# A change to a kernel

A Trainium2 kernel in raw Bass for eight cores. Each change is traced through the code before it is run; then its result is given, and at the end why.

## The inputs

From the reference program:

~~~python
kernel_name = 'mk_xattn_ffn_d1_seqx_r4_cef4a8'
~~~

The reference program's inputs, by name, type and shape, before any split over the cores:

~~~text
x: float32 [16, 256, 512]
ctx_2048: float32 [16, 256, 512]
L0_xattn_Wq: float32 [256, 256]
L0_xattn_bq: float32 [256]
L0_xattn_Wk: float32 [256, 256]
L0_xattn_bk: float32 [256]
L0_xattn_Wv: float32 [256, 256]
L0_xattn_bv: float32 [256]
L0_xattn_Wo: float32 [256, 256]
L0_xattn_bo: float32 [256]
L0_ffn_A: float32 [8, 64, 512]
L0_ffn_B: float32 [8, 512, 64]
L0_ffn_Wr: float32 [8, 512]
L0_ffn_br: float32 [8]
~~~

## The kernel

This version passes the check below. Parts that the changes do not touch are left out, as marked.

~~~python
from contextlib import ExitStack
import concourse.bass as bass
from concourse import mybir
F32 = mybir.dt.float32
F32R = mybir.dt.float32r
ALU = mybir.AluOpType
ACT = mybir.ActivationFunctionType
X_AXIS = mybir.AxisListType.X
P = 128
CORES = 8
ALL_BATCHES, C, T = 16, 256, 512
BATCHES = ALL_BATCHES // CORES
HEADS, KC = 16, 16
SCALE = float(KC) ** -0.5
E, R, D = 8, 64, 512
EPS = 1e-5
CH = C // P
DCH = D // P
# ... lines 19 to 26 stand in the diff
TURN_EVERY = UNITS // QUADS
WARM_UPS = 3
PAIRS = HEADS // 2
HALF = P // 2
PARTS = 3
# ... lines 32 to 38 stand in the diff
    "side": [("q1", 0), ("q1", 1), ("v0", 1), ("v1", 1), ("out0", 0), ("out1", 0), ("x_turn0", 0), ("x_turn1", 0),
             ("hidden0", 0), ("hidden_turn1", 0), ("y1", 0)],
    "s2_bank0": [("k0", 0), ("v0", 0), ("q0", 1), ("x_turn0", 1), ("hidden_turn0", 1)],
    "s2_bank1": [("q0", 0), ("v1", 0), ("x_turn1", 1), ("hidden_turn1", 1)],
    "s2_bank2": [("k1", 0), ("k0", 1), ("logits0", 1), ("y1_end", 1)],
    "s1_bank0": [("logits0", 0), ("hidden1", 0), ("y0", 0), ("y0", 1)],
    "pv_bank": [("k1", 1), ("logits1", 1)],
    "s1_bank1": [("max7", 0), ("out0", 1), ("hidden0", 1), ("y1", 1)],
    "s1_bank2": [("logits1", 0), ("hidden_turn0", 0), ("out1", 1), ("hidden1", 1)],
}
PROJECTIONS = [["k0", "q0", "k1", "q1"], ["k0", "q0", "k1", "q1"]]
STEPS_ALL = BATCHES * STEPS
# ... lines 51 to 79 stand in the diff
        bank = unit % S2_BANKS if unit < LAST_UNITS else (unit - LAST_UNITS) % (S2_BANKS + 1)
        places.append(bank)
        free.append(last.get(bank))
        last[bank] = unit
    return places, free
S2_PLACE, S2_FREE = s2_places()
def stand_alone(eng, sem):
    eng.sem_inc(sem, 1)
def xattn_experts(nc, x, ctx_in, wq_t, wk_t, wv_t, wo_t, bq, bk, bv, bo, a_t, b_t, wr_t, br, out):
    with ExitStack() as stack:
        def sb(name, shape, dt=F32):
            return stack.enter_context(nc.sbuf_tensor(name, shape, dt))
# ... lines 92 to 95 left out
        def split(name, shape):
            return sb(f"{name}_hi", shape, F32R), sb(f"{name}_lo", shape, F32R)
        wq_raw = sb("wq_raw", [P, CH, C])
        wk_raw = sb("wk_raw", [P, CH, C])
        wq = sb("wq", [P, CH, C])
        wk = sb("wk", [P, CH, C])
        wv = sb("wv", [P, CH, C])
        wo = sb("wo", [P, CH, C])
        bq_sb = sb("bq_sb", [P, CH])
        bk_sb = sb("bk_sb", [P, CH])
        bv_sb = sb("bv_sb", [P, C])
        bo_sb = sb("bo_sb", [P, CH])
# ... lines 108 to 114 stand in the diff
        minus_half = sb("minus_half", [P, CH])
        ctx = [sb(f"ctx{b}", [P, CH, T]) for b in range(BATCHES)]
        xn = [sb(f"xn{b}", [P, CH, T]) for b in range(BATCHES)]
        q_hi = sb("q_hi", [P, CH, T], F32R)
        q_lo = sb("q_lo", [P, CH, T], F32R)
        k_hi = sb("k_hi", [P, CH, T], F32R)
        second_qk = [sb(f"second_qk{n}", [P, T])[:, :] for n in range(2 * CH)]
        k_lo = sb("k_lo", [P, CH, T], F32R)
        q_stack = [sb(f"q_stack{b}", [P, PAIRS, T], F32R) for b in range(BATCHES)]
        k_stack = [sb(f"k_stack{b}", [P, PAIRS, T], F32R) for b in range(BATCHES)]
        neg_max = sb("neg_max", [P, QUADS, 2, 2 * PIECES])
# ... lines 126 to 128 left out
        v_ones = sb("v_ones", [P, QUADS, PIECES, V_ROW])
# ... lines 130 to 133 left out
        x2 = [part[:, :, :].bitcast(F32) for part in (q_hi, k_hi)]
        xn2 = hidden = sb("row_tiles", [P, CH, T])
        y_out = sb("y_out", [P, CH, T])
        xn2_t_parts = hidden_t_parts = split("turned_rows", [P, CH, DCH, P])
        stats1 = sb("stats1", [P, CH, 6])
        mean_var1 = sb("mean_var1", [P, CH, 2])
        var_eps1 = sb("var_eps1", [P, CH])
        rstd1 = sb("rstd1", [P, CH])
        minus_mean1 = sb("minus_mean1", [P, CH])
        shift1 = sb("shift1", [P, CH])
        stats2 = sb("stats2", [P, CH, 6])
# ... lines 145 to 150 stand in the diff
        exp_logit = sb("exp_logit", [P, CH, E])
        exp_sum = sb("exp_sum", [P, CH, 1])
        weight = sb("weight", [P, CH, 1])
        is_top = sb("is_top", [P, CH, E])
        top_rank = sb("top_rank", [P, CH, E])
        best_rank = sb("best_rank", [P, CH, 1])
        chosen = sb("chosen", [P, CH, E])
        gate = sb("gate", [P, CH, E])
        s1_bank = [bank(f"s1_bank{i}") for i in range(S1_BANKS)]
        s2_bank = [bank(f"s2_bank{i}") for i in range(S2_BANKS)]
# ... lines 161 to 166 left out
        bank_of = {turn: banks[name] for name, turns in BANK_TURNS.items() for turn in turns}
        for n in range(BATCHES * QUADS - 1):
            bank_of[f"max{n}", 0] = s1_bank[turn_slot(n) % S1_BANKS]
# ... lines 170 to 180 left out
        x_in = [[sem(f"x{b}_in{c}") for c in range(CH)] for b in range(BATCHES)]
        ctx_in_sem = [sem(f"ctx{b}_in") for b in range(BATCHES)]
        x_again_in = [sem(f"x{b}_again_in") for b in range(BATCHES)]
        weights_paired = sem("weights_paired")
        shift1_done = sem("shift1_done")
        weights_hi_done = sem("weights_hi_done")
        weights_lo_done = sem("weights_lo_done")
        stack_in = [sem(f"stack_in{c}") for c in range(CH)]
        max_rows_in = [sem(f"max_rows_in{q}") for q in range(QUADS)]
        out_stored = [sem(f"out_stored{t}") for t in range(CH)]
        s1_ready = sem("s1_ready")
        max_done = sem("max_done")
# ... lines 193 to 213 left out
        hidden_done = sem("hidden_done")
# ... lines 215 to 227 left out
        route_done = sem("route_done")
# ... lines 229 to 235 left out
        later_loads = [(wo[:, :, :], wo_t), (bo_sb[:, :], bo), (wr_raw[:, :, :], wr_t), (br_sb[:, :], br.rearrange("e o -> o e").partition_broadcast(P))]
# ... lines 237 to 240 left out
        def _(sp):
# ... lines 242 to 246 left out
            def stack_rows(name, b):
# ... lines 248 to 255 left out
                for n, part in zip(rows, (hi, hi, lo)):
                    if part is lo:
                        sp.wait_ge(qk_lo_done, projected(name, b))
                    sp.dma_start(to[b][n:P:4, 4 * c:4 * c + 4, :].bitcast(F32),
                                 part[:, c, :].bitcast(F32)).then_inc(stack_in[c], 16)
# ... lines 261 to 263 left out
            def stack_max(n):
                b, q = n // QUADS, n % QUADS
# ... lines 266 to 290 left out
            def load_later_weights():
                for to, src in later_loads:
                    sp.dma_start(to, src).then_inc(later_weights_in, 16)
                sp.wait_ge(qk_ready, projected("q1", 0))
# ... lines 295 to 297 left out
            def load_b():
                sp.wait_ge(qk_ready, projected("q1", 1))
# ... lines 300 to 312 left out
            stack_rows("k1", 1)
            stack_max(1)
            stack_rows("q1", 1)
            for b in range(BATCHES):
# ... lines 317 to 320 left out
            for n in range(4, BATCHES * QUADS):
# ... lines 322 to 327 left out
            sp.wait_ge(out_stored[0], 16 * BATCHES)
            sp.wait_ge(out_stored[1], 16 * (BATCHES + 1))
        @block.gpsimd
        def _(pool):
            nc.gpsimd.memset(ident[:, :], 0.0).then_inc(ident_set, 1)
            nc.gpsimd.memset(v_ones[:, :, :, :], 0.0).then_inc(ident_set, 1)
            for e in range(E):
                last = nc.gpsimd.memset(rank[:, :, e:e + 1], float(E - e))
            last.then_inc(ident_set, 1)
# ... lines 337 to 340 left out
            for q in range(QUADS):
                last = nc.gpsimd.memset(quad_v(q)[:, :, :, KC:KC + 1], 1.0)
            last.then_inc(ident_set, 1)
            pool.wait_ge(ident_set, 6)
            def bias_v(b, q):
# ... lines 346 to 348 left out
                if b * STEPS + (4 * q + 4 - STEPS) > 0:
                    pool.wait_ge(pv_done, b * STEPS + (4 * q + 4 - STEPS))
                stand_alone(pool, passed)
                bias = bv_sb[:, 64 * q:64 * q + 64].rearrange("p (i k) -> p i k", k=KC)
                nc.gpsimd.tensor_tensor(
                    quad_v(q)[:, :, :, 0:KC], v_plain[:, :, 64 * q:64 * q + 64].rearrange("p s (i k) -> p s i k", k=KC),
                    bias.unsqueeze(1).to_broadcast([P, PIECES, 4, KC]), ALU.add).then_inc(v_ones_done, 1)
# ... lines 356 to 361 left out
            def normalise(batch, q):
                pool.wait_ge(norm_done, batch * NORM + (QUAD_NORM[q] + 2))
                stand_alone(pool, passed)
                half = slice(KC * (q % 2), KC * (q % 2) + KC)
                nc.gpsimd.tensor_tensor(normed[:, :, half], turned[:, :, 0:KC],
                                        inv_sum[:, :, :].to_broadcast([P, BLOCKS, KC]), ALU.mult).then_inc(norm_done, 1)
            def layernorm2(batch, c):
                pool.wait_ge(rstd2_done, batch * 2 + (c + 1))
                nc.gpsimd.tensor_scalar(xn2[:, c, :], x2[batch][:, c, :], mean_var2[:, c, 0:1], rstd2[:, c:c + 1],
# ... lines 371 to 377 stand in the diff
                pool.wait_ge(weights_hi_done, n + 1)
                nc.gpsimd.tensor_tensor(parts[1][:, rows, :], raw[half][:, :, :], parts[0][:, rows, :],
                                        ALU.subtract).then_inc(weights_lo_done, 1)
            def root(b, stats, mean_var, var_eps, rstd, stats_sem, need, var_sem, var_count, rstd_sem):
                pool.wait_ge(stats_sem, need)
                stand_alone(pool, passed)
                nc.gpsimd.tensor_scalar(var_eps, mean_var, EPS, None, ALU.add).then_inc(var_sem, 1)
                pool.wait_ge(var_sem, var_count)
                nc.gpsimd.tensor_tensor(rstd, var_eps, minus_half[:, 0:rstd.shape[1]],
# ... lines 387 to 402 left out
            for q in range(QUADS):
# ... lines 404 to 406 left out
            split_router()
            for half in range(2):
                split_half(a_parts, a_raw, half, 1 + half)
            for q in range(2):
                normalise(0, q)
            for q in range(2):
                bias_v(1, q)
            normalise(0, 2)
# ... lines 415 to 417 left out
            normalise(0, 3)
# ... lines 419 to 422 left out
            normalise(1, 0)
# ... lines 424 to 426 left out
        def _(act):
            def exps(batch, step, i):
                act.wait_ge(s2_ready, batch * UNITS + (4 * step + i + 1))
                if i == 0:
                    if batch * STEPS + (step - 1) > 0:
                        act.wait_ge(pv_done, batch * STEPS + (step - 1))
                nc.scalar.activation(probs[:, step % 2, i ^ 1, :], s2_bank[S2_PLACE[batch * UNITS + 4 * step + i]][:, :], ACT.Exp,
                                     scale=SCALE).then_inc(exp_done, 1)
            def high_part(batch, name):
# ... lines 436 to 440 left out
                nc.scalar.activation(hi[:, chunk, :], bank_of[name, batch][:, :], ACT.Identity,
                                     bias=bias[:, chunk:chunk + 1]).then_inc(qk_hi_done, 1)
                if batch:
                    nc.scalar.activation(second_qk[n - 5], bank_of[name, batch][:, :], ACT.Identity,
                                         bias=bias[:, chunk:chunk + 1]).then_inc(qk_raw_done, 1)
            def v_out(batch, half):
# ... lines 447 to 449 left out
                nc.scalar.copy(v_plain[:, 2 * half:2 * half + 2, :].rearrange("p s c -> p (s c)"),
                               bank_of[f"v{half}", batch][:, :]).then_inc(v_plain_done, 1)
            def max_high(n):
                act.wait_ge(max_turned, n + 1)
                if n:
                    act.wait_ge(max_rows_in[(n - 1) % QUADS], 32 * ((n - 1) // QUADS + 1))
                nc.scalar.copy(max_rows[:, 0, :], bank_of[f"max{n}", 0][0:4 * PIECES, 0:P]).then_inc(max_hi_done, 1)
            def x_turn(batch, t):
# ... lines 458 to 460 left out
                nc.scalar.copy(xn2_t_parts[0][:, t, :, :].rearrange("p d r -> p (d r)"),
                               bank_of[f"x_turn{t}", batch][:, :]).then_inc(xn2_t_hi_done, 1)
            def hidden_turn(batch, t):
                act.wait_ge(hidden_turned, batch * 2 + (t + 1))
                act.wait_ge(hidden_ready, batch * 2 + (t + 1))
                nc.scalar.copy(hidden_t_parts[0][:, t, :, :].rearrange("p d r -> p (d r)"),
                               bank_of[f"hidden_turn{t}", batch][:, :]).then_inc(hidden_t_hi_done, 1)
            def layernorm1(c):
                act.wait_ge(shift1_done, 2)
                nc.scalar.activation(xn[1][:, c, :], xn[1][:, c, :], ACT.Identity, bias=shift1[:, c:c + 1],
                                     scale=rstd1[:, c:c + 1]).then_inc(xn_done, 1)
            def pair_heads(to, raw, kc):
                nc.scalar.copy(to[:, kc, :].rearrange("p (c a m) -> p c a m", c=CH, a=2),
                               raw[:, kc, :].rearrange("p (c m a) -> p c a m", c=CH, a=2)).then_inc(weights_paired, 1)
            def fill_rows(to, value, done):
                wide = to.shape[1] * T
                act.wait_ge(ident_set, 4)
                nc.scalar.activation(to.rearrange("p h t -> p (h t)"), minus_half[:, 0:1].to_broadcast([P, wide]),
# ... lines 479 to 490 stand in the diff
                    at = (g, i)
                    if at == ACT_AT["value_first"]:
                        v_out(0, 1)
                        fill_rows(q_stack[1][:, 4:8, :], 0.0, q_stack_set[CH])
                    for name in PROJECTIONS[1]:
                        if at == ACT_AT[name]:
                            high_part(1, name)
                    if at == ACT_AT["split_router"]:
                        split_router()
                    if at in ACT_AT["split_a"]:
                        split_half(a_parts, a_raw, ACT_AT["split_a"].index(at), a_in)
                    if at in ACT_AT["value_second"]:
                        v_out(1, ACT_AT["value_second"].index(at))
                    if at in ACT_AT["split_b"]:
# ... lines 505 to 518 stand in the diff
                    if unit == LAST_UNITS - 1:
                        logit_exp(0, 1)
                hidden_turn(0, 1)
            fill_rows(q_stack[0][:, 0:4, :], 0.0, q_stack_set[0])
            for n, (to, raw) in enumerate(((wk, wk_raw), (wq, wq_raw))):
                act.wait_ge(first_weights_in[n], 16)
                for kc in range(CH):
                    pair_heads(to, raw, kc)
            act.wait_ge(bk_in, 32)
            high_part(0, "k0")
# ... lines 529 to 536 left out
            for g in range(STEPS_ALL):
                step(g)
            tail()
            for t in range(CH):
                x_turn(1, t)
# ... lines 542 to 545 left out
        def _(dve):
            def set_keys(c):
                nc.vector.memset(k_stack[0][:, 4 * c:4 * c + 4, :].bitcast(F32), 1.0).then_inc(k_stack_set[c], 1)
            def row_max(batch, q, piece, i):
                unit = batch * UNITS + 16 * q + 4 * piece + i
                dve.wait_ge(s1_ready, unit + 1)
                nc.vector.tensor_reduce(neg_max[:, q, i % 2, PIECES * (i // 2) + piece:PIECES * (i // 2) + piece + 1],
                                        s1_bank[s1_slot(unit) % S1_BANKS][:, :], X_AXIS, ALU.max,
                                        negate=True).then_inc(max_done, 1)
            def max_low(n):
                dve.wait_ge(max_hi_done, n + 1)
                nc.vector.tensor_tensor(max_rows[:, 1, :], bank_of[f"max{n}", 0][0:4 * PIECES, 0:P], max_rows[:, 0, :],
                                        ALU.subtract).then_inc(max_lo_done, 1)
            def low_part(name):
# ... lines 560 to 562 left out
                nc.vector.scalar_tensor_tensor(
                    out=lo[:, chunk, :], in0=bank_of[name, 0][:, :], scalar=bias[:, chunk:chunk + 1],
                    in1=hi[:, chunk, :], op0=ALU.add, op1=ALU.subtract).then_inc(qk_lo_done, 1)
            def turn_quad(batch, q):
                first = batch * NORM + QUAD_NORM[q]
                if first > 0:
                    dve.wait_ge(norm_done, first)
                dve.wait_ge(pv_done, batch * STEPS + (4 * q + 4))
                nc.vector.transpose(turned[:, :, :].rearrange("p n k -> p (n k)"),
                                    pv_bank[:, :]).then_inc(norm_done, 1)
            def normalise(batch, q):
                first = batch * NORM + QUAD_NORM[q]
                dve.wait_ge(norm_done, first + 1)
                nc.vector.reciprocal(inv_sum[:, :, :], turned[:, :, KC:KC + 1]).then_inc(norm_done, 1)
                if batch == 0 or q == 0:
                    return
                dve.wait_ge(norm_done, first + 2)
                half = slice(KC * (q % 2), KC * (q % 2) + KC)
                nc.vector.tensor_tensor(normed[:, :, half], turned[:, :, 0:KC],
                                        inv_sum[:, :, :].to_broadcast([P, BLOCKS, KC]),
                                        ALU.mult).then_inc(norm_done, 1)
            def turn_back(batch, q):
# ... lines 585 to 588 left out
            def hidden_high():
                dve.wait_ge(hidden_turned, 1)
                dve.wait_ge(hidden_ready, 1)
                nc.vector.tensor_copy(hidden_t_parts[0][:, 0, :, :].rearrange("p d r -> p (d r)"),
                                      bank_of["hidden_turn0", 0][:, :]).then_inc(hidden_t_hi_done, 1)
            def turned_low(batch, parts, name, t, need_sem, need, done):
                dve.wait_ge(need_sem, need)
                hi, lo = (part[:, t, :, :].rearrange("p d r -> p (d r)") for part in parts)
                nc.vector.tensor_tensor(lo, bank_of[f"{name}{t}", batch][:, :], hi, ALU.subtract).then_inc(done, 1)
# ... lines 598 to 612 left out
            def residual(batch, c):
# ... lines 614 to 616 left out
                nc.vector.scalar_tensor_tensor(
                    out=x2[batch][:, c, :], in0=bank_of[f"out{c}", batch][:, :], scalar=bo_sb[:, c:c + 1],
                    in1=x2[batch][:, c, :], op0=ALU.add, op1=ALU.add).then_inc(x2_done, 1)
            def statistics2(batch, c):
                dve.wait_ge(x2_done, batch * 2 + (c + 1))
                statistics(c, x2[batch], stats2, stats2_done)
            def layernorm2(batch, c):
                dve.wait_ge(rstd2_done, batch * 2 + (c + 1))
                scale_rows(c, xn2, x2[batch], mean_var2, rstd2, xn2_done)
            def route_start(batch, t):
# ... lines 627 to 648 stand in the diff
                n = (batch * CH + t) * ROUTE
# ... lines 650 to 658 stand in the diff
            def gate_hidden(batch, t):
                dve.wait_ge(route_done, (batch * CH + (t + 1)) * ROUTE)
                dve.wait_ge(hidden_ready, batch * 2 + (t + 1))
                nc.vector.tensor_tensor(
                    hidden[:, t, :].rearrange("p (e r) -> p e r", e=E),
                    bank_of[f"hidden{t}", batch][:, :].rearrange("p (e r) -> p e r", e=E),
                    gate[:, t, :].unsqueeze(2).to_broadcast([P, E, R]), ALU.mult).then_inc(hidden_done, 1)
            def result(batch, t):
                dve.wait_ge(y_ready, batch * 2 + (t + 1))
                if batch > 0:
                    dve.wait_ge(out_stored[t], batch * 16)
                nc.vector.tensor_tensor(y_out[:, t, :], bank_of[f"y{t}", batch][:, :], x2[batch][:, t, :],
                                        ALU.add).then_inc(y_done, 1)
            def result_end():
                for half in range(2):
# ... lines 674 to 677 left out
                    nc.vector.tensor_tensor(y_out[:, 1, to], bank_of[("y1", "y1_end")[half], 1][:, to], x2[1][:, 1, to],
                                            ALU.add).then_inc(y_done, 1)
            def step(g):
                for i in range(4):
                    at = (g, i)
                    row_max(g // STEPS, g % STEPS // PIECES, g % PIECES, i)
                    if g % QUADS == 0 and g > 0 and i == 1:
                        max_low(g // QUADS - 1)
                    if at in DVE_AT["normalise"]:
                        n = DVE_AT["normalise"].index(at)
                        normalise(n // QUADS, n % QUADS)
                    if at in DVE_AT["turn_back"]:
                        n = DVE_AT["turn_back"][at]
                        turn_back(n // QUADS, n % QUADS)
                    if at in DVE_AT["residual"]:
                        residual(0, DVE_AT["residual"].index(at))
                    if at in DVE_AT["statistics2"]:
                        statistics2(0, DVE_AT["statistics2"].index(at))
                    if at in DVE_AT["aggregate2"]:
                        c = DVE_AT["aggregate2"].index(at)
                        mean_variance(0, c, stats2, mean_var2, stats2_done, 2 * c + 1)
                    if at in DVE_AT["x_turn"]:
                        t = DVE_AT["x_turn"].index(at)
                        turned_low(0, xn2_t_parts, "x_turn", t, xn2_t_hi_done, t + 1, xn2_t_lo_done)
                    if at in DVE_AT["turn"]:
                        n = DVE_AT["turn"].index(at)
                        turn_quad(n // QUADS, n % QUADS)
            def tail():
                max_low(BATCHES * QUADS - 1)
                route_start(0, 0)
# ... lines 708 to 717 stand in the diff
            def finish():
                turn_quad(1, 3)
                normalise(1, 3)
                turn_back(1, 3)
                turned_low(0, hidden_t_parts, "hidden_turn", 1, hidden_t_hi_done, 2, hidden_t_lo_done)
                residual(1, 0)
                statistics2(1, 0)
                mean_variance(1, 0, stats2, mean_var2, stats2_done, 1)
                residual(1, 1)
                layernorm2(1, 0)
                statistics2(1, 1)
                mean_variance(1, 1, stats2, mean_var2, stats2_done, 3)
                result(0, 0)
                turned_low(1, xn2_t_parts, "x_turn", 0, xn2_t_hi_done, 3, xn2_t_lo_done)
                layernorm2(1, 1)
                result(0, 1)
                turned_low(1, xn2_t_parts, "x_turn", 1, xn2_t_hi_done, 4, xn2_t_lo_done)
# ... lines 735 to 752 left out
            low_part("k0")
            low_part("q0")
            statistics1(1, 0)
            low_part("k1")
# ... lines 757 to 759 left out
            low_part("q1")
            for g in range(STEPS_ALL):
# ... lines 762 to 765 left out
        def _(pe):
# ... lines 767 to 770 left out
            def wait_for_slot(slot):
                last = slot - S1_BANKS
                turns = max(0, (last - 1) // (TURN_EVERY + 1))
                if turns and last == turn_slot(turns - 1):
                    pe.wait_ge(max_lo_done, turns)
                elif last >= 0:
                    pe.wait_ge(max_done, last - turns + 1)
            def scores_for_max(batch, s, i):
# ... lines 779 to 782 left out
                slot = s1_slot(batch * UNITS + 4 * s + i)
# ... lines 784 to 787 left out
            def scores_less_max(batch, s, i):
                q = s // PIECES
                if s % PIECES == 0 and i == 0:
                    pe.wait_ge(max_rows_in[q], batch * 32 + 32)
                    if batch == 0 and q == 0:
                        pe.wait_ge(v_plain_done, 2)
                        pe.wait_ge(qk_raw_done, 2)
                unit = batch * UNITS + 4 * s + i
                queries, keys, rows = operands(batch, s, i ^ 1)
                if S2_FREE[unit] is not None:
                    pe.wait_ge(exp_done, S2_FREE[unit] + 1)
                elif S2_PLACE[unit] == S2_BANKS:
                    pe.wait_ge(max_lo_done, BATCHES * QUADS)
                nc.tensor.matmul(s2_bank[S2_PLACE[unit]][:, :], keys[:, rows], queries,
                                 start=True, stop=True).then_inc(s2_ready, 1)
            def probs_times_v(batch, s):
                q, piece = s // PIECES, s % PIECES
                if piece == 0:
                    pe.wait_ge(v_ones_done, batch * 4 + (q + 1))
                    last = QUAD_NORM[q - 1] if q else QUAD_NORM[QUADS - 1] - NORM
                    if batch * NORM + (last + 1) > 0:
                        pe.wait_ge(norm_done, batch * NORM + (last + 1))
                    else:
                        pe.wait_ge(qk_raw_done, 3)
                pe.wait_ge(exp_done, batch * UNITS + (4 * s + 4))
                for i in range(4):
                    last = nc.tensor.matmul(pv_bank[32 * i:32 * i + 32, :], v_ones[:, q, piece, (KC + 1) * i:(KC + 1) * i + 32],
                                            probs[:, s % 2, i, :], start=piece == 0, stop=piece == PIECES - 1)
                last.then_inc(pv_done, 1)
            bank_free = {
                ("v0", 0): (qk_lo_done, 1), ("v1", 0): (qk_lo_done, 2), ("k0", 1): (qk_lo_done, 3),
                ("q0", 1): (v_plain_done, 1), ("q1", 1): (qk_lo_done, 4), ("v0", 1): (qk_raw_done, 4), ("v1", 1): (v_plain_done, 3),
# ... lines 820 to 827 stand in the diff
                ("logits0", 1): (exp_done, BATCHES * UNITS),
                ("y1_end", 1): (route_done, (2 * CH - 1) * ROUTE),
                ("logits1", 1): (norm_done, NORM + (QUAD_NORM[QUADS - 1] + 1)),
                ("hidden0", 1): (x2_done, 3), ("hidden1", 1): (x2_done, 4),
                ("hidden_turn0", 1): (xn2_t_lo_done, 3), ("hidden_turn1", 1): (xn2_t_lo_done, 4),
                ("y0", 1): (y_done, 1), ("y1", 1): (hidden_done, 3),
            }
            def wait_for_bank(name, batch):
                if (name, batch) in bank_free:
                    pe.wait_ge(*bank_free[name, batch])
            def products(chunks):
                return [(part, other, chunk) for part, other in ((0, 0), (0, 1), (1, 0)) for chunk in range(chunks)]
            def project(name, batch, weights, source, c, kc, columns):
                last = nc.tensor.matmul(bank_of[name, batch][:, columns], weights[:, kc, P * c:P * c + P],
                                        source[batch][:, kc, columns], start=kc == 0, stop=kc == CH - 1)
                if kc == CH - 1 and columns.stop == T:
                    last.then_inc(qk_ready, 1)
# ... lines 845 to 858 left out
            def value(batch, half, n, chunks):
# ... lines 860 to 864 left out
                for kc in chunks:
                    last = nc.tensor.matmul(bank_of[f"v{half}", batch][:, C * n:C * n + C], ctx[batch][:, kc, rows],
                                            wv[:, kc, :], start=kc == 0, stop=kc == CH - 1)
                if n == 1 and chunks[-1] == CH - 1:
                    last.then_inc(v_ready, 1)
            def output(batch, c, kc):
                if kc == 0:
                    wait_for_bank(f"out{c}", batch)
                    pe.wait_ge(later_weights_in, 16 * len(later_loads))
                pe.wait_ge(norm_done, batch * NORM + (QUAD_NORM[2 * kc + 1] + 4))
                last = nc.tensor.matmul(bank_of[f"out{c}", batch][:, :], wo[:, kc, P * c:P * c + P],
                                        heads[kc][:, :], start=kc == 0, stop=kc == 1)
                if kc == 1:
                    last.then_inc(out_ready, 1)
            def turn_max(n):
                if n < BATCHES * QUADS - 1:
# ... lines 881 to 883 left out
                pe.wait_ge(max_done, TURN_EVERY * (n + 1))
                nc.tensor.matmul(bank_of[f"max{n}", 0][0:4 * PIECES, 0:P],
                                 neg_max[:, n % QUADS, :, :].rearrange("p a k -> p (a k)"),
                                 ident[:, :], start=True, stop=True).then_inc(max_turned, 1)
            def turn_x(batch, t):
                wait_for_bank(f"x_turn{t}", batch)
                pe.wait_ge(xn2_done, batch * 2 + (t + 1))
                for d in range(DCH):
                    last = nc.tensor.transpose(bank_of[f"x_turn{t}", batch][:, P * d:P * d + P],
                                               xn2[:, t, P * d:P * d + P], ident[:, :])
                last.then_inc(x_turned, 1)
            def router(batch, t):
# ... lines 896 to 905 stand in the diff
                    wait_for_bank(f"hidden{t}", batch)
                    pe.wait_ge(weights_lo_done, 3)
                    pe.wait_ge(xn2_t_hi_done, batch * 2 + (t + 1))
                for n in range(3 * unit, 3 * unit + 3):
                    if n == 2 * DCH:
                        pe.wait_ge(xn2_t_lo_done, batch * 2 + (t + 1))
                    part, a_part, d = products(DCH)[n]
                    last = nc.tensor.matmul(bank_of[f"hidden{t}", batch][:, :], xn2_t_parts[part][:, t, d, :],
                                            a_parts[a_part][:, d, :], start=n == 0, stop=n == 11)
                if unit == 3:
                    last.then_inc(hidden_ready, 1)
            def turn_hidden(batch, t):
                wait_for_bank(f"hidden_turn{t}", batch)
                pe.wait_ge(hidden_done, batch * 2 + (t + 1))
                for d in range(DCH):
                    last = nc.tensor.transpose(bank_of[f"hidden_turn{t}", batch][:, P * d:P * d + P],
                                               hidden[:, t, P * d:P * d + P], ident[:, :])
                last.then_inc(hidden_turned, 1)
            def expert_out(batch, t, unit):
# ... lines 925 to 928 left out
                for n in range(2 * unit, 2 * unit + 2):
                    if n == 2 * DCH:
                        pe.wait_ge(hidden_t_lo_done, batch * 2 + (t + 1))
                    part, b_part, d = products(DCH)[n]
                    last = nc.tensor.matmul(bank_of[f"y{t}", batch][:, :], hidden_t_parts[part][:, t, d, :],
                                            b_parts[b_part][:, d, :], start=n == 0, stop=n == 11)
                if unit == 5:
                    last.then_inc(y_ready, 1)
            def expert_out_end(half):
# ... lines 938 to 942 left out
                for n in range(12):
                    part, b_part, d = products(DCH)[n]
                    last = nc.tensor.matmul(bank_of[name, 1][:, to], hidden_t_parts[part][:, 1, d, :],
                                            b_parts[b_part][:, d, to], start=n == 0, stop=n == 11)
                last.then_inc(y_ready, 1)
            def beside(g, half):
                at = (g, half)
                if g % QUADS == 0 and g > 0 and half == 0:
                    turn_max(g // QUADS - 1)
                for n in range(2):
                    if at == PE_AT["value_first"][n]:
# ... lines 954 to 957 left out
                        if at == PE_AT[f"key{c}"][n]:
                            key(1, c, n % CH, columns)
                        if at == PE_AT[f"query{c}"][n]:
                            query(1, c, n % CH, columns)
                for n in range(8):
                    if at == PE_AT["value_second"][n]:
                        value(1, n // 4, n // 2 % 2, [n % 2])
                for n in range(4):
                    if at == PE_AT["out"][n]:
# ... lines 967 to 1014 stand in the diff
            def finish():
                output(1, 0, 0)
                turn_hidden(0, 1)
                for unit in range(1, 3):
                    expert_out(0, 0, unit)
                for c in range(CH):
                    output(1, c, 1)
                for unit in range(3, 6):
                    expert_out(0, 0, unit)
                for unit in range(3):
# ... lines 1025 to 1028 left out
                expert_in(1, 0, 0)
                turn_x(1, 1)
                router(1, 0)
                for unit in range(1, 4):
                    expert_in(1, 0, unit)
                expert_in(1, 1, 0)
                router(1, 1)
                turn_hidden(1, 0)
                for unit in range(1, 4):
                    expert_in(1, 1, unit)
# ... lines 1039 to 1056 left out
            for g in range(STEPS_ALL):
# ... lines 1058 to 1060 left out
def kernel(**inputs):
# ... lines 1062 to 1073 left out
    expert_b = a["L0_ffn_B"].transpose(0, 2, 1).reshape(DCH, P, D).transpose(1, 0, 2)
    arrays = {
# ... lines 1076 to 1080 left out
        "a_t": columns(a["L0_ffn_A"].reshape(E * R, D)), "b_t": expert_b,
        "wr_t": columns(a["L0_ffn_Wr"]), "br": a["L0_ffn_br"].reshape(E, 1),
# ... lines 1083 to 1085 left out
    for core in range(CORES):
        mine = slice(BATCHES * core, BATCHES * core + BATCHES)
# ... lines 1088 to 1092 left out
    args.append(nc.dram_tensor("out_dram", (BATCHES, C, T), F32, kind="ExternalOutput").ap())
# ... lines 1094 to 1096 left out
~~~

## The check

Each version is built for the chip and then run in the instruction-level simulator with its race detector on. The run must end, and the outputs must be finite and agree with the reference within bounds. A version can fail by a data race, a semaphore race, a deadlock, NaN or inf, wrong values, a read of memory that it has not written, or a refusal by the build. The simulator fills memory that was never written with NaN and refuses most reads of bytes that still belong to an earlier tile.

## Change 1, to the kernel above

~~~diff
--- before.py
+++ after.py
@@ -19,8 +19,7 @@
 QUADS = HEADS // 4
 PIECES = T // P
 STEPS = QUADS * PIECES
-PAIR_LAG = 11
-LAG = (PAIR_LAG + 1) // 2
+LAG = 6
 UNITS = 4 * STEPS
 S1_BANKS = 3
 S2_BANKS = 3
@@ -32,7 +31,7 @@
 SPARE = 3
 NORM = 14
 QUAD_NORM = [0, 3, 7, 10]
-ROUTE = 10
+ROUTE = 11
 BLOCKS = T // 32
 V_ROW = 3 * (KC + 1) + 32
 BANK_TURNS = {
@@ -51,29 +50,29 @@
 PE_AT = {
     "value_first": [(0, 1), (1, 0)],
     "key0": [(1, 1), (1, 1), (2, 0), (2, 1)], "query0": [(3, 0), (3, 0), (3, 1), (4, 0)],
-    "key1": [(4, 1), (4, 1), (5, 0), (5, 1)], "query1": [(6, 0), (7, 0), (8, 0), (9, 0)],
-    "value_second": [(10 + n, 0) for n in range(8)],
-    "out": [(24, 0), (24, 1), (25, 1), (26, 0)], "x_turn": [(28, 0), (29, 0)],
-    "expert_in0": [(30, 0), (30, 0), (30, 1), (31, 0)],
+    "key1": [(4, 1), (4, 1), (5, 0), (5, 1)], "query1": [(6, 0), (6, 1), (7, 1), (8, 1)],
+    "value_second": [(9 + n, 1) for n in range(8)],
+    "out": [(24, 1), (25, 0), (26, 0), (26, 1)], "x_turn": [(28, 1), (29, 1)],
+    "expert_in0": [(30, 0), (30, 0), (31, 0)],
 }
 ACT_AT = {
-    "value_first": (1, 0), "k0": (2, 4), "q0": (4, 3), "k1": (6, 0), "q1": (9, 2),
-    "split_router": (5, 3), "value_second": [(13, 2), (17, 2)], "split_a": [(10, 2), (11, 2)],
-    "split_b": [(20, 2), (21, 2)], "x_turn": [(28, 2), (29, 2)],
+    "value_first": (1, 0), "k0": (2, 4), "q0": (4, 3), "k1": (6, 0), "q1": (8, 4),
+    "split_router": (5, 3), "value_second": [(12, 4), (16, 4)], "split_a": [(9, 4), (10, 4)],
+    "split_b": [(20, 1), (21, 1)], "x_turn": [(29, 0), (30, 0)],
 }
 DVE_AT = {
-    "residual": [(25, 0), (26, 2)], "statistics2": [(25, 1), (26, 3)], "aggregate2": [(25, 3), (27, 1)],
-    "x_turn": [(28, 3), (29, 3)],
-    "turn": [(4 * n + 9, 3) for n in range(BATCHES * QUADS - 2)],
-    "normalise": [(10, 3), (14, 3), (18, 3), (22, 3), (27, 0), (30, 3)],
-    "turn_back": {(16, 1): 1, (23, 3): 3},
+    "residual": [(25, 2), (27, 0)], "statistics2": [(25, 3), (27, 1)], "aggregate2": [(26, 1), (27, 3)],
+    "x_turn": [(29, 1), (30, 1)],
+    "turn": [(4 * n + 10, 1) for n in range(BATCHES * QUADS - 2)],
+    "normalise": [(11, 1), (15, 1), (19, 1), (23, 1), (27, 2), (31, 1)],
+    "turn_back": {(16, 3): 1, (24, 1): 3},
 }
 def s1_slot(unit):
     return unit + max(0, (unit - 2) // TURN_EVERY)
 def turn_slot(n):
     return TURN_EVERY * (n + 1) + 2 + n
 LAST_UNITS = BATCHES * UNITS - TURN_EVERY
-TAIL_UNITS = 4 * STEPS_ALL - 2 * PAIR_LAG
+TAIL_UNITS = 4 * (STEPS_ALL - LAG)
 def s2_places():
     places, free, last = [], [], {}
     for unit in range(BATCHES * UNITS):
@@ -108,7 +107,7 @@
         a_parts = split("a", [P, DCH, E * R])
         b_parts = split("b", [P, DCH, D])
         wr_raw = sb("wr_raw", [P, DCH, E])
-        wr_parts = split("wr", [P, DCH, E])
+        wr_pair = sb("wr_pair", [P, DCH, 2 * E], F32R)
         br_sb = sb("br_sb", [P, E])
         ident = sb("ident", [P, P])
         rank = sb("rank", [P, CH, E])
@@ -145,6 +144,7 @@
         mean_var2 = sb("mean_var2", [P, CH, 2])
         var_eps2 = sb("var_eps2", [P, CH])
         rstd2 = sb("rstd2", [P, CH])
+        part_logit = sb("part_logit", [P, CH, E])
         logit = sb("logit", [P, CH, E])
         top = sb("top", [P, CH, 1])
         below_top = sb("below_top", [P, CH, E])
@@ -371,7 +371,7 @@
                                         ALU.subtract, ALU.mult).then_inc(xn2_done, 1)
             def split_router():
                 pool.wait_ge(weights_hi_done, 1)
-                nc.gpsimd.tensor_tensor(wr_parts[1][:, :, :], wr_raw[:, :, :], wr_parts[0][:, :, :],
+                nc.gpsimd.tensor_tensor(wr_pair[:, :, E:2 * E], wr_raw[:, :, :], wr_pair[:, :, 0:E],
                                         ALU.subtract).then_inc(weights_lo_done, 1)
             def split_half(parts, raw, half, n):
                 rows = slice(2 * half, 2 * half + 2)
@@ -479,12 +479,12 @@
                                      ACT.Copy, bias=value, scale=0.0).then_inc(done, 1)
             def split_router():
                 act.wait_ge(later_weights_in, 16 * len(later_loads))
-                nc.scalar.copy(wr_parts[0][:, :, :], wr_raw[:, :, :]).then_inc(weights_hi_done, 1)
+                nc.scalar.copy(wr_pair[:, :, 0:E], wr_raw[:, :, :]).then_inc(weights_hi_done, 1)
             def split_half(parts, raw, half, loaded):
                 act.wait_ge(loaded, 32)
                 nc.scalar.copy(parts[0][:, 2 * half:2 * half + 2, :], raw[half][:, :, :]).then_inc(weights_hi_done, 1)
             def logit_exp(batch, t):
-                act.wait_ge(route_done, (batch * CH + t) * ROUTE + 3)
+                act.wait_ge(route_done, (batch * CH + t) * ROUTE + 4)
                 nc.scalar.activation(exp_logit[:, t, :], below_top[:, t, :], ACT.Exp).then_inc(exp_logit_done, 1)
             def step(g):
                 for i in range(5):
@@ -505,14 +505,14 @@
                         split_half(b_parts, b_raw, ACT_AT["split_b"].index(at), b_in)
                     if at in ACT_AT["x_turn"]:
                         x_turn(0, ACT_AT["x_turn"].index(at))
-                    if g % QUADS == 0 and g > 0 and i == 1:
+                    if g % QUADS == 0 and g > 0 and i == 2:
                         max_high(g // QUADS - 1)
-                    unit = 4 * g + i - 2 * PAIR_LAG
-                    if i < 4 and unit >= 0:
-                        exps(unit // UNITS, unit % UNITS // 4, unit % 4)
+                    if i < 4 and g >= LAG:
+                        exps((g - LAG) // STEPS, (g - LAG) % STEPS, i)
             def tail():
-                max_high(BATCHES * QUADS - 1)
                 for unit in range(TAIL_UNITS, BATCHES * UNITS):
+                    if unit == TAIL_UNITS + 1:
+                        max_high(BATCHES * QUADS - 1)
                     exps(unit // UNITS, unit % UNITS // 4, unit % 4)
                     if unit == LAST_UNITS - 4:
                         logit_exp(0, 0)
@@ -627,22 +627,25 @@
                 n = (batch * CH + t) * ROUTE
                 wide = [P, E]
                 dve.wait_ge(logits_ready, batch * CH + (t + 1))
-                nc.vector.tensor_tensor(logit[:, t, :], bank_of[f"logits{t}", batch][:, 0:E], br_sb[:, :],
+                logits = bank_of[f"logits{t}", batch]
+                nc.vector.tensor_tensor(part_logit[:, t, :], logits[:, 0:E], br_sb[:, :], ALU.add).then_inc(route_done, 1)
+                dve.wait_ge(route_done, n + 1)
+                nc.vector.tensor_tensor(logit[:, t, :], logits[:, E:2 * E], part_logit[:, t, :],
                                         ALU.add).then_inc(route_done, 1)
-                dve.wait_ge(route_done, n + 1)
+                dve.wait_ge(route_done, n + 2)
                 nc.vector.tensor_reduce(top[:, t, :], logit[:, t, :], X_AXIS, ALU.max).then_inc(route_done, 1)
-                dve.wait_ge(route_done, n + 2)
+                dve.wait_ge(route_done, n + 3)
                 nc.vector.tensor_tensor(below_top[:, t, :], logit[:, t, :], top[:, t, :].to_broadcast(wide),
                                         ALU.subtract).then_inc(route_done, 1)
                 nc.vector.tensor_tensor(is_top[:, t, :], logit[:, t, :], top[:, t, :].to_broadcast(wide),
                                         ALU.is_equal).then_inc(route_done, 1)
-                dve.wait_ge(route_done, n + 4)
+                dve.wait_ge(route_done, n + 5)
                 nc.vector.tensor_tensor(top_rank[:, t, :], is_top[:, t, :], rank[:, t, :],
                                         ALU.mult).then_inc(route_done, 1)
-                dve.wait_ge(route_done, n + 5)
+                dve.wait_ge(route_done, n + 6)
                 nc.vector.tensor_reduce(best_rank[:, t, :], top_rank[:, t, :], X_AXIS,
                                         ALU.max).then_inc(route_done, 1)
-                dve.wait_ge(route_done, n + 6)
+                dve.wait_ge(route_done, n + 7)
                 nc.vector.tensor_tensor(chosen[:, t, :], top_rank[:, t, :], best_rank[:, t, :].to_broadcast(wide),
                                         ALU.is_equal).then_inc(route_done, 1)
             def route_gate(batch, t):
@@ -650,9 +653,9 @@
                 dve.wait_ge(exp_logit_done, batch * CH + (t + 1))
                 nc.vector.tensor_reduce(exp_sum[:, t, :], exp_logit[:, t, :], X_AXIS,
                                         ALU.add).then_inc(route_done, 1)
-                dve.wait_ge(route_done, n + 8)
+                dve.wait_ge(route_done, n + 9)
                 nc.vector.reciprocal(weight[:, t, :], exp_sum[:, t, :]).then_inc(route_done, 1)
-                dve.wait_ge(route_done, n + 9)
+                dve.wait_ge(route_done, n + 10)
                 nc.vector.scalar_tensor_tensor(
                     out=gate[:, t, :], in0=chosen[:, t, :], scalar=1.0 / R, in1=weight[:, t, :].to_broadcast([P, E]),
                     op0=ALU.mult, op1=ALU.mult).then_inc(route_done, 1)
@@ -708,10 +711,10 @@
                 turn_back(1, 1)
                 route_gate(0, 0)
                 gate_hidden(0, 0)
+                turn_quad(1, 2)
                 route_start(0, 1)
-                turn_quad(1, 2)
+                normalise(1, 2)
                 route_gate(0, 1)
-                normalise(1, 2)
                 hidden_high()
                 turned_low(0, hidden_t_parts, "hidden_turn", 0, hidden_t_hi_done, 1, hidden_t_lo_done)
                 gate_hidden(0, 1)
@@ -820,8 +823,8 @@
                 ("out0", 0): (v_plain_done, 4), ("out1", 0): (x2_done, 1), ("x_turn0", 0): (x2_done, 2),
                 ("x_turn1", 0): (xn2_t_lo_done, 1), ("hidden0", 0): (xn2_t_lo_done, 2),
                 ("logits0", 0): (max_done, BATCHES * UNITS - 2), ("max7", 0): (max_done, BATCHES * UNITS - 1),
-                ("logits1", 0): (max_done, BATCHES * UNITS), ("hidden1", 0): (route_done, 1),
-                ("hidden_turn0", 0): (route_done, ROUTE + 1), ("hidden_turn1", 0): (hidden_done, 1),
+                ("logits1", 0): (max_done, BATCHES * UNITS), ("hidden1", 0): (route_done, 2),
+                ("hidden_turn0", 0): (route_done, ROUTE + 2), ("hidden_turn1", 0): (hidden_done, 1),
                 ("y0", 0): (hidden_done, 2), ("y1", 0): (hidden_t_lo_done, 2),
                 ("out0", 1): (exp_done, BATCHES * UNITS), ("out1", 1): (hidden_t_lo_done, 1),
                 ("x_turn0", 1): (exp_done, BATCHES * UNITS), ("x_turn1", 1): (exp_done, BATCHES * UNITS),
@@ -896,10 +899,10 @@
                 wait_for_bank(f"logits{t}", batch)
                 pe.wait_ge(weights_lo_done, 1)
                 pe.wait_ge(xn2_t_lo_done, batch * 2 + (t + 1))
-                for n in range(12):
-                    part, w_part, d = products(DCH)[n]
-                    last = nc.tensor.matmul(bank_of[f"logits{t}", batch][:, 0:E], xn2_t_parts[part][:, t, d, :],
-                                            wr_parts[w_part][:, d, :], start=n == 0, stop=n == 11)
+                for part in range(2):
+                    for d in range(DCH):
+                        last = nc.tensor.matmul(bank_of[f"logits{t}", batch][:, 0:2 * E], xn2_t_parts[part][:, t, d, :],
+                                                wr_pair[:, d, :], start=part == 0 and d == 0, stop=part == 1 and d == DCH - 1)
                 last.then_inc(logits_ready, 1)
             def expert_in(batch, t, unit):
                 if unit == 0:
@@ -967,48 +970,47 @@
                         output(0, n // 2, n % 2)
                 if at in PE_AT["x_turn"]:
                     turn_x(0, PE_AT["x_turn"].index(at))
-                for unit in range(4):
+                for unit in range(3):
                     if at == PE_AT["expert_in0"][unit]:
                         expert_in(0, 0, unit)
             def step(g):
                 for half in range(2):
                     for i in range(2 * half, 2 * half + 2):
                         scores_for_max(g // STEPS, g % STEPS, i)
-                        if 4 * g + i >= 2 * PAIR_LAG:
-                            less_max(4 * g + i - 2 * PAIR_LAG)
-                    if half == 1 and g >= LAG:
-                        probs_times_v((g - LAG) // STEPS, (g - LAG) % STEPS)
+                        if g >= LAG:
+                            scores_less_max((g - LAG) // STEPS, (g - LAG) % STEPS, i)
+                    if half == 0 and g > LAG:
+                        probs_times_v((g - LAG - 1) // STEPS, (g - LAG - 1) % STEPS)
                     beside(g, half)
-            def less_max(unit):
-                scores_less_max(unit // UNITS, unit % UNITS // 4, unit % 4)
             def tail():
                 units = iter(range(TAIL_UNITS, BATCHES * UNITS))
                 def next_less_max(count):
                     for _ in range(count):
-                        less_max(next(units))
+                        unit = next(units)
+                        scores_less_max(unit // UNITS, unit % UNITS // 4, unit % 4)
                 next_less_max(2)
+                expert_in(0, 0, 3)
                 turn_max(BATCHES * QUADS - 1)
+                next_less_max(2)
+                probs_times_v(1, 9)
                 router(0, 0)
                 next_less_max(2)
                 probs_times_v(1, 10)
                 next_less_max(2)
                 router(0, 1)
                 expert_in(0, 1, 0)
+                next_less_max(4)
                 probs_times_v(1, 11)
-                next_less_max(4)
                 expert_in(0, 1, 1)
                 turn_hidden(0, 0)
-                next_less_max(2)
+                next_less_max(4)
                 probs_times_v(1, 12)
-                next_less_max(2)
                 expert_in(0, 1, 2)
-                next_less_max(2)
+                next_less_max(4)
                 probs_times_v(1, 13)
-                next_less_max(2)
                 expert_in(0, 1, 3)
-                next_less_max(2)
+                next_less_max(4)
                 probs_times_v(1, 14)
-                next_less_max(2)
                 output(1, 1, 0)
                 expert_out(0, 0, 0)
                 probs_times_v(1, 15)
~~~

### Trace

1. The diff, hunk by hunk.
- `LAG = 6` replaces `PAIR_LAG = 11`: the second scores pass trails by 24 units, not 22.
- `ROUTE` 10→11: `route_done` counts.
- `PE_AT`, `ACT_AT`, `DVE_AT`: places of side work; `expert_in0` has three entries. `TAIL_UNITS` is 4*(32-6)=104.
- `wr_pair` [P, 4, 16] F32R replaces `wr_parts`; `part_logit` is new, 64 bytes per partition.
- Pool and ACT `split_router` write halves of `wr_pair`.
- ACT: `logit_exp` waits +4, `max_high` moves to i == 2, exps go by whole steps; in the tail `max_high(7)` precedes unit 105.
- DVE: `route_start` takes two PSUM adds; later waits shift; `turn_quad(1, 2)` now precedes `route_start(0, 1)`.
- PE: `bank_free` counts; router of 8 matmuls onto 16 columns; a new step and tail order.

2. Route counts. `route_start` now increments for part_logit, logit, top, below_top, is_top, top_rank, best_rank, chosen: 8. `route_gate` adds exp_sum, weight, gate: 11 = `ROUTE`. Each consumer's wait: logit at n+1, top at n+2, below_top and is_top at n+3, top_rank at n+5, best_rank at n+6, chosen at n+7, weight at n+9, gate at n+10. `logit_exp` reads below_top, increment 4, and waits for 4. All agree.

3. Router arithmetic. `wr_pair[:, :, 0:E]` is written by ACT as the high part, `E:2 * E` by Pool as raw minus high. PE waits `weights_lo_done` 1, which follows Pool's wait on `weights_hi_done` 1, so both halves are written. Columns 0–7 sum (x_hi+x_lo)·w_hi and columns 8–15 sum (x_hi+x_lo)·w_lo; the two adds join them with the bias. This adds only the lo·lo term to the earlier three products. The start flag is set for part 0, d 0 alone: one accumulation group, 16 columns in one bank. Each DVE add has one PSUM tensor and one SBUF tensor, within the Trainium skill's PSUM page limit of one PSUM tensor input.

4. Bank release after logits. s1_bank0 goes logits0 → hidden1; both PSUM reads are route increments 1 and 2, and `("hidden1", 0): (route_done, 2)` covers both. s1_bank2 goes logits1 → hidden_turn0 with 11+2=13: the same. `y1_end` waits 33, all of (1,0)'s route. No collision there.

5. First part of the schedule. Can the projections jam? PE query1 ends at (8,1); ACT high_part q1 is at (8,4); `("v0", 1)` waits `qk_raw_done` 4, and value_second starts at (9,1). v0 ends at (12,1), copied at (12,4); v1 starts at (13,1) under `v_plain_done` 3, ends at (16,1), copied at (16,4). The first less-max unit is at g=6 and waits `qk_raw_done` 2, given at ACT (4,3). pv(0,0) at g=7 waits `qk_raw_done` 3, given at ACT (6,0). Every wait points backwards.

6. `max_high` at i == 2. For g=8: PE issues units 32, 33, less-max units 8, 9, pv(0,0), then `turn_max(1)`. Less-max unit 9 needs exp 6 (ACT step 7). ACT's exps 8 and 9 need only those PE units and `pv_done` 1, then `max_high(1)` runs; DVE waits in `max_low` after row_max i=1, as PE's `turn_max` wait of 32 maxima allows. Closed.

7. Probs double buffer. exps of step s wait `pv_done` s-1, so steps through s-2 are consumed. pv(k) is issued at g=k+7 in half 0 and needs `exp_done` 4k+4 from ACT step k+6; exp of step k+2 runs at g=k+8. At the batch seam, pv(1,0) at g=23 needs `norm_done` 11: turn 3 at DVE (22,1), which needs `pv_done` 16 from PE g=22 half 0. pv(0,4) at g=11 needs norm 1 from DVE (10,1). Good.

8. Outputs. output(0,0,1) at (25,0) needs norm 14, turn_back at DVE (24,1); unit 100 is slot 106, whose last is 103 = `turn_slot(5)`, so PE waits `max_lo_done` 6, also given at DVE (24,1). out1 at (26,0) needs x2 1, DVE (25,2). aggregate2 at (26,1) and (27,3) alternates with statistics at (25,3) and (27,1), so counts 1 and 3 are met in order. turn_x at (28,1), ACT at (29,0), DVE at (29,1), turn_x 1 at (29,1), ACT at (30,0), DVE at (30,1). `expert_in(0,0,0)` at (30,0) waits `xn2_t_lo_done` 2: DVE reaches it after row_max of unit 121, which PE issued before the wait. No cycle.

9. PE tail against ACT. Units used: 2+2+2+2+4+4+4+4 = 24, from 104 to 127; the last in-loop pv is (1,8), and the tail begins at (1,9). `max_high(7)` after exp 104 waits `turn_max(7)`, which follows less-max 104 and 105; those need exps 101 and 102. `logit_exp(0, 0)` after exp 108 needs router(0,0), issued before unit 108, and DVE's `max_low(7)`, whose ACT side is already past.

10. The risky reorder: `turn_quad(1, 2)` before `route_start(0, 1)`. It waits `pv_done` 28, pv(1,11), which needs `exp_done` 112. ACT issues exp 111 and only then `logit_exp(0, 1)`, which waits `route_done` 15 from that `route_start`. Before pv(1,11), PE issues units 112–115: 112 needs exp 111, 113 exp 109, 114 exp 110, 115 `max_lo_done` 8. None needs exp 112. So pv(1,11) completes, then `turn_quad`, `route_start`, `logit_exp`, exp 112. It holds by exactly one step of ACT order. hidden_turn0 follows pv(1,11) on PE and needs 13, then available.

11. Rest of the tail. pv(1,12) needs norm 22, the transpose just passed; units 116–119 need exps 112–115; units 120–127 follow likewise. exps of step 14 need pv(1,12). `hidden_high` overwrites turned row 0 (aliased with xn2's) after `hidden_turned` 1; router(0,0), router(0,1) and expert_in(0,0) precede turn_hidden on PE, and the Trainium skill's TensorE page has matmuls complete in program order. `gate_hidden(0, 1)` needs expert_in(0,1,3), whose PE predecessors wait on nothing later in DVE. `expert_out(0,0,0)` then gets `hidden_done` 2.

12. Semaphores: `route_done` is DVE's alone; `norm_done` keeps its chain order, turn_back(1,1) before `turn_quad(1, 2)` before `normalise(1, 2)`. Pool's queue around normalise(1,0) and `finish` lines 735–752 are left out; the printed counts give no conflict with them. Space growth is 64 bytes.

13. No fault is found. The riskiest wait is `turn_quad(1, 2)` ahead of `route_start(0, 1)`, closed by ACT issuing exp 111 before `logit_exp(0, 1)`; the riskiest new access is the second PSUM read of logits, closed by `(route_done, 2)` and `ROUTE + 2`. The forecast is a pass.

Verdict before the run: it passes the check (chance of passing: 89 in 100).

### Result

The version passed the check.

## Why change 1 passed

A near version deadlocked:

~~~text
DeadlockException: Deadlock detected!
simulate(): machine quiescent with 24 timeline(s) still parked — deadlock:
  Core 0: ACT is stuck at I-685 (EventSemaphore, just before kernel.py:433): s2_ready (Sem139) is 124 and must be >= 125. Everything found on this core that adds to it has run; PE I-2098 (Matmult, kernel.py:804) is the last in program order.
  Core 0: SP is stuck at I-165 (EventSemaphore, just before kernel.py:273): y_done (Sem165) is 0 and must be >= 1. DVE I-1173 (TensorTensor, kernel.py:673) would add 1, but comes 17 instructions after I-1142, where DVE is stuck; 4 more instructions would add to it.
[cut]
~~~

From that version to this one:

~~~diff
--- before.py
+++ after.py
@@ -999,17 +999,18 @@
                 next_less_max(2)
                 router(0, 1)
-                for unit in range(2):
-                    expert_in(0, 1, unit)
+                expert_in(0, 1, 0)
+                next_less_max(4)
                 probs_times_v(1, 11)
+                expert_in(0, 1, 1)
+                turn_hidden(0, 0)
                 next_less_max(4)
-                turn_hidden(0, 0)
+                probs_times_v(1, 12)
                 expert_in(0, 1, 2)
-                probs_times_v(1, 12)
                 next_less_max(4)
+                probs_times_v(1, 13)
                 expert_in(0, 1, 3)
-                probs_times_v(1, 13)
                 next_less_max(4)
+                probs_times_v(1, 14)
                 output(1, 1, 0)
-                probs_times_v(1, 14)
                 expert_out(0, 0, 0)
                 probs_times_v(1, 15)
~~~

The place where this version could most easily break is the count of second-pass score units in PE's `tail()`. ACT runs `for unit in range(TAIL_UNITS, BATCHES * UNITS)`, that is 104 to 127, and each exp waits `s2_ready` for unit + 1. PE has no such loop: the calls are written out by hand and must add up to 24. Here they do: four `next_less_max(2)` make 8 and four `next_less_max(4)` make 16, so 104 + 24 = 128.

The near version has only three `next_less_max(4)` in the printed hunk. It issues 104 to 123, and `s2_ready` ends at 124. The message says exactly that: ACT needs 125, and "Everything found on this core that adds to it has run". Exp 124 therefore never starts. pv(1,15) needs `exp_done` 128, and DVE is likely stuck in `turn_quad(1, 3)`, which needs `pv_done` 32; the message does not name that wait. SP waits for `y_done` behind it.

The hunk puts a `next_less_max(4)` before each of pv(1,11) to pv(1,14). The rule comes from the code: a wait is met only if at least that many increments are issued, and unused entries of `units` raise no error. The move of `turn_quad(1, 2)` also holds, since pv(1,11) needs only `exp_done` 112.

On a chip. No chip run of this version is shown, and a pass in the simulator leaves that open.

The trace in hindsight. The forecast was right. Step 9 decided it with "2+2+2+2+4+4+4+4 = 24, from 104 to 127", which recounts correctly and is the sum that the near version misses by 4. Step 10 also recounts: pv(1,11) needs exps through 111, which precede `logit_exp(0, 1)`.

One step has a false detail. Step 6, "PE issues units 32, 33, less-max units 8, 9, pv(0,0)": at g=8 the argument is 8 - 6 - 1 = 1, so it is pv(0,1); pv(0,0) runs at g=7. Its conclusion stands, as pv(0,1) needs `exp_done` 8, given by ACT step 7.

The result settles the doubt that step 12 left open about Pool's queue and the unprinted part of `finish`.

To carry over. When a software pipeline's lag changes and one engine drains it with hand-placed calls while another loops over a range, add up the hand-placed calls and compare the total with the loop's length. Then check each reordered wait against the other engine's program order.
